# A change to a kernel

A Trainium2 kernel in raw Bass. Each change is traced through the code before it is run; then its result is given, and at the end why.

## The kernel

This version passes the check below. Parts that the changes do not touch are left out, as marked.

~~~python
import numpy as np
import concourse.bass as bass
from concourse import mybir
from contextlib import ExitStack
F32 = mybir.dt.float32
F32R = mybir.dt.float32r
BF16 = mybir.dt.bfloat16
U32 = mybir.dt.uint32
F16 = mybir.dt.float16
ALU = mybir.AluOpType
ACT = mybir.ActivationFunctionType
AX_X = mybir.AxisListType.X
P = 128
HEADS = 16
MASKED = -1e30
# ... lines 16 to 20 left out
        self.n, self.parity = n, parity
def due(window, slot, slots, items, first, span=1):
    n, parity = window
    for back in range(BACK + 1):
        k = slot + slots * back - first
        if 0 <= k < span:
            at = n - back if back else n
            if not isinstance(at, int) or 0 <= at < items:
                yield Item(at, (parity - back) % 2), k
def after_first(steps):
    return [(item, k) for item, k in steps if not (isinstance(item.n, int) and item.n == 0)]
def wait_for(eng, sem, per, item, c):
    if isinstance(item.n, int):
        if per * item.n + c > 0:
            eng.wait_ge(sem, per * item.n + c)
    else:
        eng.wait_ge(sem, item.n * per + c if c else item.n * per)
def wait_for_all(eng, *waits):
    values = []
    for sem, per, item, c in waits:
# ... lines 41 to 44 left out
    for (sem, _, item, _), value in zip(waits, values):
        if not isinstance(item.n, int) or value > 0:
            eng.wait_ge(sem, value)
def run_windows(eng, items, emit, peeled=BACK):
    for w in range(peeled):
        emit((w, w % 2))
    with eng.Fori(0, (items - peeled) // 2) as pair:
        for parity in range(2):
# ... lines 53 to 59 stand in the diff
    HD = D // HEADS
    QT = S // P
    VW = 3 * HD + 2
    SLOTS = 12 * GROUPS
    SCALE = float(HD) ** -0.5
# ... lines 65 to 71 left out
    OUT = LIN + 4
    MAX_AT = LIN + 25
# ... lines 74 to 81 left out
    MAX_UNITS = [(0, (0, 1, 2, 3)), (1, (0, 1)), (1, (2, 3)), (2, (0,)), (2, (1,)), (2, (2,)), (2, (3,)),
                 (3, (0,)), (3, (1,)), (3, (2,)), (3, (3,))]
    NMAX = len(MAX_UNITS)
    ST_UNITS = [((0, 0),), ((1, 0), (3, 3 * P)), ((2, 0),)]
# ... lines 86 to 91 stand in the diff
        def sb(name, shape, dt):
            return stack.enter_context(nc.sbuf_tensor(name, shape, dt))
        def sem(name):
            return stack.enter_context(nc.semaphore(name))
        with ExitStack() as place:
            place.enter_context(nc.sbuf_tensor("first_at", [P, 4, KT, S], F32))
# ... lines 98 to 102 left out
        prob_lo = sb("prob_lo", [P, 4, S], F16)
        W = {w: sb(f"w{w}", [P, 2, KT, D], F32R) for w in "vkq"}
        heads = sb("heads", [P, GROUPS, 2, 4, S], F32R)
        raw = sb("raw", [P, RAW, D], F32)
# ... lines 107 to 130 stand in the diff
        lo_done = sem("lo_done")
        lin_step = sem("lin_step")
# ... lines 133 to 144 stand in the diff
        rows_loaded = [sem(f"rows_loaded{i}") for i in range(2)]
        st_done = sem("st_done")
        exp_done = sem("exp_done")
# ... lines 148 to 154 stand in the diff
        firsts = {"v": W["v"], "c": acts["c"], "k": W["k"], "q": W["q"]}
        def first_split(kind, split_chunk):
            g = [f for f, _ in FIRST].index(kind)
            for j in range(KT):
# ... lines 159 to 161 left out
        def _(sp):
            sources = {"v": weights["v"], "c": cT[0], "k": weights["k"], "q": weights["q"]}
            for g, (kind, _) in enumerate(FIRST):
                for j in range(KT):
                    sp.dma_start(first[:, g, j, :], sources[kind][j * P:(j + 1) * P, :]
                                 ).then_inc(first_loaded[g * KT + j], 16)
# ... lines 168 to 176 stand in the diff
                if isinstance(item.n, int):
                    return a[item.n, j * P:(j + 1) * P, :]
                return a[bass.ds(sp.snap(item.n), 1), j * P:(j + 1) * P, :].rearrange("a p s -> (a p) s")
            def emit(window):
                for s in range(SLOTS):
# ... lines 182 to 188 stand in the diff
                            wait_for_all(sp, (lin_out, len(UNITS), item, UNITS.index(("q", t)) + 1),
# ... lines 190 to 196 left out
                    for j in range(KT):
# ... lines 198 to 201 left out
                        for item, _ in after_first(due(window, s, SLOTS, B, X_LOAD + 2 * j)):
                            src = source(xT, item, j)
                            wait_for_all(sp, (lo_done, NCHUNK, item, chunk_of("c", j) + 1))
                            sp.dma_start(raw[:, j, :], src).then_inc(raw_loaded[j], 16)
                    for t in range(GROUPS):
                        for item, _ in due(window, s, SLOTS, B, PV_AT + 12 * t + 14):
                            f = t * P
                            if isinstance(item.n, int):
# ... lines 210 to 219 stand in the diff
                            both = heads[96:98, t, 0, :, :].bitcast(F32).rearrange("p h (q a n) -> p (h q) a n",
# ... lines 221 to 224 left out
            run_windows(sp, B, emit)
# ... lines 226 to 245 stand in the diff
                        w = ST_WIDTH[k % 3]
                        wait_for(pool, exp_done, SLOTS, item, k + 1)
                        wait_for(pool, pv_done, SLOTS, item, k + 1 - 4)
                        pool.tensor_tensor(prob_lo[:, k % 4, 0:w], probs[:, k % PROBS, 0:w],
                                           prob_hi[:, k % 4, 0:w], ALU.subtract).then_inc(pl_done, 1)
            run_windows(pool, B, emit)
        @block.scalar
        def _(act):
            def split(item, kind, j):
                wait_for(act, raw_loaded[j], 32, item, 16 if kind == "x" else 0)
                act.activation(acts[kind][:, 0, j, :], raw[:, j, :], ACT.Copy).then_inc(hi_done, 1)
            def split_first(n, src, parts):
                act.wait_ge(first_loaded[n], 16)
                act.activation(parts[:, 0, :], src, ACT.Copy).then_inc(hi_done, 1)
# ... lines 260 to 266 stand in the diff
                        if isinstance(window[0], int) and (window[0], s) == (0, at):
# ... lines 268 to 281 stand in the diff
                        else:
                            for item, _ in due(window, s, SLOTS, B, OUT + 4 * n):
                                wait_for(act, lin_step, SLOTS, item, 4 * n + 4)
                                wait_for(act, heads_loaded[(t - 2) % GROUPS], 192, item, 192 if t > 1 else 0)
# ... lines 286 to 306 left out
        def _(dve):
# ... lines 308 to 311 left out
            def split_first(n, src, parts):
                dve.wait_ge(hi_done, n + 1)
                dve.tensor_tensor(parts[:, 1, :], src, parts[:, 0, :], ALU.subtract).then_inc(lo_done, 1)
# ... lines 315 to 321 stand in the diff
                        if isinstance(window[0], int) and (window[0], s) == (0, at):
                            first_split(kind, split_first)
                    for t in range(GROUPS):
# ... lines 325 to 339 stand in the diff
                                          ).then_inc(rows_ready, 1)
                    for j in range(KT):
                        for item, _ in after_first(due(window, s, SLOTS, B, CTX_SPLIT + 2 * j + 2)):
                            split(item, "c", j)
                        for item, _ in due(window, s, SLOTS, B, X_SPLIT + 2 * j + 2):
# ... lines 345 to 361 stand in the diff
                                                  ).then_inc(v_lo, 1)
                        else:
                            qk = "qk".index(kind)
                            for item, _ in due(window, s, SLOTS, B, OUT + 4 * n):
                                wait_for(dve, kq_hi, len(KQ_INDEX), item, KQ_INDEX[kind, t] + 1)
                                dve.scalar_tensor_tensor(out=stage[:, t % 2, qk, 1, :], in0=lin_ps[:, n % 2, :],
                                                         scalar=bias[kind][:, t:t + 1], in1=stage[:, t % 2, qk, 0, :],
                                                         op0=ALU.add, op1=ALU.subtract).then_inc(lin_out, 1)
                    for t in range(GROUPS):
                        for item, k in due(window, s, SLOTS, B, MAX_AT + 12 * t, 12):
                            if k < NMAX:
                                q, hs = MAX_UNITS[k]
                                n = NMAX * t + k
# ... lines 375 to 413 stand in the diff
                n = NMAX * t + k
                if k == 0:
# ... lines 416 to 424 stand in the diff
                for n, (kind, t) in enumerate(UNITS):
                    a = acts["x" if kind == "q" else "c"]
                    for item, j in due(window, s, SLOTS, B, LIN + 4 * n, 4):
                        first = isinstance(item.n, int) and item.n == 0
                        if n == 0 and first:
                            pe.wait_ge(lo_done, KT + j + 1)
# ... lines 431 to 451 left out
            def transposed_scores(window, s, opens):
                for item, k in due(window, s, SLOTS, B, ST_AT, SLOTS):
# ... lines 454 to 458 left out
                    for m, (kt, at) in enumerate(ST_UNITS[c]):
                        w = S - kt * P
                        last = pe.matmul(st_ps[:, k % 2, at:at + w], heads[0:98, t, 1, i, kt * P:(kt + 1) * P],
                                         heads[0:98, t, 0, i, kt * P:S], start=(opens and m == 0), stop=not opens,
                                         skip_group_check=True)
                    if not opens:
                        last.then_inc(st_done, 1)
            def values(window, s):
                for item, k in due(window, s, SLOTS, B, PV_AT, SLOTS):
                    h, c = k // 3, k % 3
# ... lines 469 to 475 stand in the diff
                            col = at + (q - kt) * P
                            o = o_ps[:, h % 2, q * VW:(q + 1) * VW]
                            v = V[:, item.parity, kt, h, :]
                            pe.matmul(o[:, 0:3 * HD + 1], prob_hi[:, k % 4, col:col + P], v[:, 0:3 * HD + 1],
                                      start=(k % 3 == 0 and q == 0), stop=False, skip_group_check=True)
                            last = pe.matmul(o[:, HD:3 * HD + 1], prob_lo[:, k % 4, col:col + P],
                                             v[:, HD:3 * HD + 1], start=False, stop=(c == 2),
                                             skip_group_check=True)
                    last.then_inc(pv_done, 1)
            def masks(window, s, opens):
                for item, k in due(window, s, SLOTS, B, ST_AT, SLOTS):
                    unit = ST_UNITS[k % 3]
# ... lines 488 to 495 stand in the diff
                for s in range(SLOTS):
# ... lines 497 to 502 left out
                    else:
                        values(window, s)
                        masks(window, s, True)
                        transposed_scores(window, s, False)
# ... lines 507 to 513 stand in the diff
    def __init__(self, nc, stack, d, ff):
        self.RAW, self.U, self.bytes = 4, 2, 0
        with ExitStack() as place:
            def sb(name, shape):
                self.bytes += 4 * int(np.prod(shape[1:]))
                return place.enter_context(nc.sbuf_tensor(name, shape, F32))
            self.raw = sb("raw2", [P, self.RAW, d])
            self.o_in = sb("o_in", [P, self.U, d])
# ... lines 522 to 527 stand in the diff
        self.x_loaded = stack.enter_context(nc.semaphore("x_loaded"))
        self.front_loaded = stack.enter_context(nc.semaphore("front_loaded"))
        self.back_loaded = stack.enter_context(nc.semaphore("back_loaded"))
    def load_blocks(self, sp, u, rows, loaded):
        for b in range(P // 32):
            src = rows.rearrange("(a t) (j b f) -> b t j a f", t=32, f=32, b=P // 32)[b]
            dst = self.o_in[32 * b:32 * b + 32, u, :].rearrange("t (j a f) -> t j a f", f=32, a=P // 32)
            sp.dma_start(dst, src).then_inc(loaded[u], 16)
    def load_tokens(self, sp, ctx_rows, x):
# ... lines 537 to 543 stand in the diff
            sp.dma_start(self.raw[:, n, :], wo[n * P:(n + 1) * P, :]).then_inc(self.raw_loaded[n], 16)
        for names, loaded in ((FRONT_VECTORS, self.front_loaded), (BACK_VECTORS, self.back_loaded)):
            for v in names:
# ... lines 547 to 552 stand in the diff
    KT, FT = D // P, FF // P
    U = early.U
    T = U * P
    CHUNKS = N // T
    SLOTS = FT
# ... lines 558 to 561 left out
    OTR = 2
    PROJ = 5
# ... lines 564 to 571 left out
    RAW = early.RAW
    PEELED = 4
    with ExitStack() as stack:
        def sb(name, shape, dt):
            return stack.enter_context(nc.sbuf_tensor(name, shape, dt))
# ... lines 577 to 583 stand in the diff
        Wo = sb("Wo", [P, 2, KT, D], F32R)
        W1 = sb("W1", [P, 2, KT, FF], F32R)
        W2 = sb("W2", [P, 2, FT, D], F32R)
        turned = sb("turned", [P, 2, 2, KT, T], F32R)
        block_turned = sb("block_turned", [P, KT, P], F32)
        x1 = sb("x1", [P, 2, U, D], F32)
# ... lines 590 to 595 stand in the diff
        sd = sb("sd", [P, 2, U], F32)
        ve = sb("ve", [P, 2, U], F32)
        rs = sb("rs", [P, 2, 3, U], F32)
        acc = stack.enter_context(nc.psum_tensor("acc", [P, 2, U, 512], F32))
        h_ps = stack.enter_context(nc.psum_tensor("h_ps", [P, 2, 512], F32))
# ... lines 601 to 606 stand in the diff
        x1_loaded = [sem(f"x1_loaded{u}") for u in range(U)]
# ... lines 608 to 636 left out
        def split_slot(n):
            return OTR + 1 if n < KT else PROJ + (n - KT) * 3 // 4
        def weights_due(window, slot):
            if isinstance(window[0], int) and window[0] < BACK:
# ... lines 641 to 646 stand in the diff
            for i in range(2):
                sp.wait_ge(early.stored[i], all_stored)
            def token_rows(a, item):
                if isinstance(item.n, int):
                    return a[item.n * T:(item.n + 1) * T, :]
                return a[bass.ds(sp.snap(item.n * T), T), :]
            def emit(window):
                for s in range(SLOTS):
# ... lines 655 to 670 left out
                    for item, _ in due(window, s, SLOTS, CHUNKS, STORE):
                        dst = token_rows(out, item).rearrange("(u p) n -> p u n", p=P)
                        wait_for_all(sp, (ln_out[1], U, item, U))
                        sp.dma_start(dst, y[:, :, :]).then_inc(y_stored, 16)
            run_windows(sp, CHUNKS, emit, PEELED)
# ... lines 676 to 688 stand in the diff
                            if isinstance(item.n, int) and item.n == 0:
                                pool.wait_ge(back_loaded, 16 * len(BACK_VECTORS))
                            t = x1[:, item.parity, u, :]
                            pool.tensor_tensor(t, t, vec["b2"][:, :], ALU.add).then_inc(b2_added, 1)
            run_windows(pool, CHUNKS, emit, PEELED)
        @block.scalar
        def _(act):
# ... lines 696 to 698 left out
            def emit(window):
                for s in range(SLOTS):
                    for kind, at in ((0, OTR), (1, X1_TURN)):
                        for u in range(U):
                            for item, _ in due(window, s, SLOTS, CHUNKS, at + (1 + 2 * u, u)[kind]):
                                n = U * kind + u
                                both = turned[:, item.parity, :, :, u * P:(u + 1) * P]
                                if kind:
                                    wait_for(act, x1_turned, U, item, u + 1)
                                    wait_for(act, proj_done, U, item, U)
# ... lines 709 to 715 stand in the diff
                    for item, _ in due(window, s, SLOTS, CHUNKS, NORM1):
                        root(0, item)
                    for item, _ in due(window, s, SLOTS, CHUNKS, RES2 + 1):
# ... lines 719 to 725 stand in the diff
                        act.activation(hf[:, f % 2, :], h_ps[:, f % 2, 0:T], ACT.Relu,
                                       bias=b1c[:, f:f + 1])
                        act.activation(hs[:, f % 4, 0, :], h_ps[:, f % 2, 0:T], ACT.Relu,
                                       bias=b1c[:, f:f + 1]).then_inc(h_out, 1)
            run_windows(act, CHUNKS, emit, PEELED)
        @block.vector
        def _(dve):
# ... lines 733 to 745 left out
            def normalise(norm, item, tiles):
# ... lines 747 to 756 left out
                dve.tensor_tensor(z, r, t, ALU.mult).then_inc(ln_root[norm], 1)
                wait_for(dve, ln_root[norm], 1, item, 1)
                for u, tile in enumerate(tiles):
                    wait_for(dve, ln_scaled[norm], U, item, u + 1)
# ... lines 761 to 769 stand in the diff
                                wait_for(dve, (early.o_loaded, x1_loaded)[kind][u], 64, item, 64)
                                wait_for(dve, turned_lo, 2 * U, item, U * kind + u)
                                dve.transpose(block_turned[:, :, :].bitcast(U32),
                                              o_in[:, u, :].bitcast(U32).rearrange("p (k t) -> p k t", t=P)
                                              ).then_inc((ctx_turned, x1_turned)[kind], 1)
                    for kind, at in ((0, OTR), (1, X1_TURN)):
                        for u in range(U):
                            for item, _ in due(window, s, SLOTS, CHUNKS, at + (1 + 2 * u, u)[kind]):
                                n = U * kind + u
                                wait_for(dve, turned_hi, 2 * U, item, n + 1)
# ... lines 780 to 785 stand in the diff
                        dve.tensor_tensor(dst[:, 1, :], raw[:, n % RAW, :], dst[:, 0, :], ALU.subtract
                                          ).then_inc(w_lo, 1)
# ... lines 788 to 819 left out
        @block.tensor
# ... lines 821 to 831 stand in the diff
                                for m, (aa, aw) in enumerate(((0, 0), (0, 1), (1, 0))):
                                    last = pe.matmul(front[:, u, :], turned[:, item.parity, aa, j, u * P:(u + 1) * P],
                                                     Wo[:, aw, j, :], start=(j == 0 and m == 0),
# ... lines 835 to 864 left out
def build(nc, a, out):
    tokens, d = a["x"].shape
    ctx_rows = nc.dram_tensor("ctx_rows", [tokens, d], F32, kind="Internal").ap()
    vectors = {v: a[v] for v in FRONT_VECTORS + BACK_VECTORS}
# ... lines 869 to 876 stand in the diff
    from concourse.bass_utils import run_bass_kernel_spmd
    def given(name):
        return np.asarray(inputs[name])
    def columns(v):
        return v.reshape(-1, P).T
    x, ctx = given("x"), given("ctx_1024")
    b, s, d = x.shape
    w = {n: given("L0_xattn_" + n) for n in ("Wq", "Wk", "Wv", "Wo", "W1", "W2", "bq", "bk", "bv", "bo", "b1", "b2",
# ... lines 885 to 891 stand in the diff
    for name in INPUTS:
# ... lines 893 to 898 left out
~~~

## The check

Each version is built for the chip and then run in the instruction-level simulator with its race detector on. The run must end, and the outputs must be finite and agree with the reference within bounds. A version can fail by a data race, a semaphore race, a deadlock, NaN or inf, wrong values, a read of memory that it has not written, or a refusal by the build. The simulator fills memory that was never written with NaN and refuses most reads of bytes that still belong to an earlier tile. The race detector takes semaphore waits and drains, with what follows from them, as order. Queue order serves between TensorE's matmuls and transposes, except in the row-tile case below; on another engine it does not order a compute instruction's write after an earlier compute instruction's read, whatever the distance. It also counts as data races, when nothing orders them, two engines on one PSUM bank and 32-partition quadrant, reads included; two matmuls from different row tiles of one tiling mode into one bank and quadrant; and two Pool instructions in which different Q7 cores both read or both write the same 16 partitions, the cores being counted from each operand's start partition. A wait on an engine's compute instruction covers its earlier compute instructions. Most reads of SBUF or PSUM bytes last written under another tensor's name are refused, padding included.

## Change 1, to the kernel above

~~~diff
--- before.py
+++ after.py
@@ -53,7 +53,7 @@
             emit((pair * 2 + (peeled + parity), parity))
     for w in range(items, items + BACK):
         emit((w, w % 2))
-def attention(nc, xT, cT, weights, biases, bv, ctx_rows, stored, load_early):
+def attention(nc, xT, cT, weights, biases, ctx_rows, stored, load_early):
     B, D, S = xT.shape
     KT = D // P
     GROUPS = HEADS // 4
@@ -86,6 +86,7 @@
     ST_WIDTH = [4 * P, 4 * P, 2 * P]
     FIRST = [("v", None), ("c", None), ("k", LIN + 1), ("q", LIN + 5)]
     NCHUNK = 2 * KT
+    CONSTS = 5 + 6 + 3 + 2
     RAW = KT
     PROBS = 4
     with ExitStack() as stack:
@@ -107,24 +108,23 @@
         vf = sb("vf", [P, D], F32)
         V = sb("V", [P, 2, QT, HEADS, VW], BF16)
         maxima = sb("maxima", [P, 2, QT, 4], F32)
-        negmax = sb("negmax", [P, QT, 4], F32)
         negmax_parts = sb("negmax_parts", [P, 2, 4, QT], F32)
         rows = sb("rows", [P, 2, 32], F32)
         osum = sb("osum", [P, QT, HD], F32)
-        den = sb("den", [P, QT], F32)
-        rden = sb("rden", [P, QT], F32)
         onorm = sb("onorm", [P, 2, QT, 4, HD], F32)
         bias = {"k": sb("bk", [P, GROUPS], F32), "q": sb("bq", [P, GROUPS], F32)}
-        bvb = sb("bvb", [P, D], F32)
         identb = sb("identb", [P, P], BF16)
-        mask_q = sb("mask_q", [P, S], BF16)
+        mask_q = sb("mask_q", [P, 2, P], BF16)
+        mask_q0 = sb("mask_q0", [P, 4, P], BF16)
         mask_k = sb("mask_k", [P, 2, P], BF16)
+        mask_k0 = sb("mask_k0", [P, 1, P], BF16)
         lin_ps = stack.enter_context(nc.psum_tensor("lin_ps", [P, 2, 512], F32))
         max_ps = stack.enter_context(nc.psum_tensor("max_ps", [P, 2, 512], F32))
         st_ps = stack.enter_context(nc.psum_tensor("st_ps", [P, 2, 512], F32))
         o_ps = stack.enter_context(nc.psum_tensor("o_ps", [P, 2, 512], F32))
         consts = sem("consts")
         const_loaded = sem("const_loaded")
+        first_rows = sem("first_rows")
         first_loaded = [sem(f"first_loaded{i}") for i in range(KT * len(FIRST))]
         raw_loaded = [sem(f"raw_loaded{i}") for i in range(RAW)]
         hi_done = sem("hi_done")
@@ -133,12 +133,10 @@
         kq_hi = sem("kq_hi")
         lin_out = sem("lin_out")
         v_hi = sem("v_hi")
-        v_rest = sem("v_rest")
         v_mid = sem("v_mid")
         v_lo = sem("v_lo")
         heads_loaded = [sem(f"heads_loaded{t}") for t in range(GROUPS)]
         max_done = sem("max_done")
-        max_passed = sem("max_passed")
         max_read = sem("max_read")
         neg_step = sem("neg_step")
         rows_ready = sem("rows_ready")
@@ -148,7 +146,6 @@
         pl_done = sem("pl_done")
         pv_done = sem("pv_done")
         o_step = sem("o_step")
-        o_read = sem("o_read")
         o_out = sem("o_out")
         def chunk_of(kind, j):
             return {"c": 3 * KT, "x": 4 * KT}[kind] + j
@@ -168,9 +165,10 @@
                 if kind == "c":
                     for w in "kq":
                         sp.dma_start(bias[w][:, :], biases[w]).then_inc(const_loaded, 16)
-                    sp.dma_start(bvb[:, :], bv.rearrange("(a n) -> a n", a=1).to_broadcast([P, D])
-                                 ).then_inc(const_loaded, 16)
                 if kind == "k":
+                    sp.wait_ge(consts, 1)
+                    sp.dma_start(ctx_rows.rearrange("(b s) d -> b s d", s=S)[:, 0, :],
+                                 onorm[0:B, 0, :, :, :].rearrange("p q h d -> p (q h d)")).then_inc(first_rows, 16)
                     for i in range(KT):
                         sp.dma_start(raw[:, i, :], xT[0, i * P:(i + 1) * P, :]).then_inc(raw_loaded[i], 16)
             def source(a, item, j):
@@ -182,7 +180,7 @@
                     if isinstance(window[0], int) and (window[0], s) == (B + 1, EARLY):
                         sp.wait_ge(lin_step, SLOTS * B)
                         for i in range(2):
-                            sp.wait_ge(stored[i], 16 * GROUPS // 2)
+                            sp.wait_ge(stored[i], 32 * GROUPS // 2)
                         load_early(sp)
                     for t in range(GROUPS):
                         for item, _ in due(window, s, SLOTS, B, GROUP_READY[t]):
@@ -210,10 +208,11 @@
                                 dst = ctx_rows[item.n * S:(item.n + 1) * S, f:f + P]
                             else:
                                 dst = ctx_rows[bass.ds(sp.snap(item.n * S), S), f:f + P]
+                            dst = dst.rearrange("(q p) n -> p q n", p=P)
+                            src = onorm[:, t % 2, :, :, :].rearrange("p q h d -> p q (h d)")
                             wait_for_all(sp, (o_out, HEADS, item, 4 * t + 4))
-                            sp.dma_start(dst.rearrange("(q p) n -> p q n", p=P),
-                                         onorm[:, t % 2, :, :, :].rearrange("p q h d -> p q (h d)")
-                                         ).then_inc(stored[t % 2], 16)
+                            sp.dma_start(dst[1:P, 0, :], src[1:P, 0, :]).then_inc(stored[t % 2], 16)
+                            sp.dma_start(dst[:, 1:QT, :], src[:, 1:QT, :]).then_inc(stored[t % 2], 16)
                     for t in range(GROUPS):
                         for item, _ in due(window, s, SLOTS, B, ROW_AT + 12 * t):
                             wait_for_all(sp, (rows_ready, GROUPS, item, t + 1))
@@ -226,20 +225,26 @@
         @block.gpsimd
         def _(pool):
             zeros = vf[:, 0:P // 2].bitcast(BF16)
+            pool.memset(onorm[0:B, 0, :, :, :].rearrange("p q h d -> p (q h d)"), 0.0).then_inc(consts, 1)
             pool.memset(vf[:, 0:P // 2], 0.0).then_inc(consts, 1)
-            pool.wait_ge(consts, 1)
+            pool.wait_ge(consts, 2)
             pool.memset(heads[96:98, :, 1, :, :].bitcast(F32), 1.0).then_inc(consts, 1)
-            pool.wait_ge(consts, 2)
+            pool.wait_ge(consts, 3)
             pool.memset(V[:, :, :, :, 3 * HD:VW], 1.0).then_inc(consts, 1)
-            pool.wait_ge(consts, 3)
+            pool.wait_ge(consts, 4)
             pool.affine_select(out=identb[:, :], in_=zeros, compare_op=ALU.not_equal, fill=1.0,
                                base=0, pattern=[[-1, P]], channel_multiplier=1).then_inc(consts, 1)
-            pool.memset(mask_q[:, 0:S - P], 0.0).then_inc(consts, 1)
-            pool.affine_select(out=mask_q[:, S - P:S], in_=zeros, compare_op=ALU.is_gt, fill=MASKED,
-                               base=0, pattern=[[-1, P]], channel_multiplier=1).then_inc(consts, 1)
-            for i in range(2):
-                pool.affine_select(out=mask_k[:, i, :], in_=zeros, compare_op=ALU.is_gt, fill=MASKED,
-                                   base=0, pattern=[[1, P]], channel_multiplier=-1).then_inc(consts, 1)
+            for tile, n in ((mask_q, 2), (mask_q0, 4)):
+                for i in range(n):
+                    pool.affine_select(out=tile[:, i, :], in_=zeros, compare_op=ALU.is_gt, fill=MASKED,
+                                       base=0, pattern=[[-1, P]], channel_multiplier=1).then_inc(consts, 1)
+            for tile, n in ((mask_k, 2), (mask_k0, 1)):
+                for i in range(n):
+                    pool.affine_select(out=tile[:, i, :], in_=zeros, compare_op=ALU.is_gt, fill=MASKED,
+                                       base=0, pattern=[[1, P]], channel_multiplier=-1).then_inc(consts, 1)
+            pool.wait_ge(consts, CONSTS - 2)
+            pool.memset(mask_q0[0:1, :, 0:1], 0.0).then_inc(consts, 1)
+            pool.memset(mask_k0[0:1, :, 0:1], 0.0).then_inc(consts, 1)
             def emit(window):
                 for s in range(SLOTS):
                     for item, k in due(window, s, SLOTS, B, ST_AT, SLOTS):
@@ -260,7 +265,7 @@
             for kind, at in FIRST:
                 if at is None:
                     first_split(kind, split_first)
-            act.wait_ge(const_loaded, 48)
+            act.wait_ge(const_loaded, 32)
             def emit(window):
                 for s in range(SLOTS):
                     for kind, at in FIRST:
@@ -268,14 +273,14 @@
                             first_split(kind, split_first)
                     for n, (kind, t) in enumerate(UNITS):
                         if kind == "v":
+                            for item, _ in due(window, s, SLOTS, B, OUT + 4 * n):
+                                wait_for(act, lin_step, SLOTS, item, 4 * n + 4)
+                                wait_for(act, pv_done, SLOTS, item, 1 - SLOTS)
+                                act.activation(V[:, item.parity, t, :, HD:2 * HD],
+                                               lin_ps[:, n % 2, :].rearrange("p (h d) -> p h d", d=HD), ACT.Copy
+                                               ).then_inc(v_hi, 1)
                             for item, _ in due(window, s, SLOTS, B, OUT + 4 * n + 1):
                                 wait_for(act, lin_out, len(UNITS), item, n + 1)
-                                wait_for(act, pv_done, SLOTS, item, 1 - SLOTS)
-                                act.activation(V[:, item.parity, t, :, HD:2 * HD],
-                                               vf[:, :].rearrange("p (h d) -> p h d", d=HD), ACT.Copy
-                                               ).then_inc(v_hi, 1)
-                            for item, _ in due(window, s, SLOTS, B, OUT + 4 * n + 3):
-                                wait_for(act, v_rest, QT, item, t + 1)
                                 act.activation(V[:, item.parity, t, :, 2 * HD:3 * HD],
                                                vf[:, :].rearrange("p (h d) -> p h d", d=HD), ACT.Copy
                                                ).then_inc(v_mid, 1)
@@ -315,7 +320,7 @@
             for kind, at in FIRST:
                 if at is None:
                     first_split(kind, split_first)
-            dve.wait_ge(const_loaded, 48)
+            dve.wait_ge(const_loaded, 32)
             def emit(window):
                 for s in range(SLOTS):
                     for kind, at in FIRST:
@@ -325,15 +330,13 @@
                         for item, _ in due(window, s, SLOTS, B, ROW_AT + 12 * t):
                             wait_for(dve, max_read, NMAX * GROUPS, item, NMAX * (t + 1))
                             wait_for(dve, rows_ready, GROUPS, item, t)
-                            dve.tensor_scalar(negmax[:, :, :], maxima[:, t % 2, :, :], -1e28, -1.0, ALU.max, ALU.mult
-                                              ).then_inc(neg_step, 1)
-                            wait_for(dve, neg_step, 3 * GROUPS, item, 3 * t + 1)
-                            by_head = negmax[:, :, :].rearrange("p q h -> p h q")
+                            by_head = maxima[:, t % 2, :, :].rearrange("p q h -> p h q")
                             hi, lo = negmax_parts[:, 0, :, :], negmax_parts[:, 1, :, :]
-                            dve.tensor_copy(hi.bitcast(F32R), by_head).then_inc(neg_step, 1)
-                            wait_for(dve, neg_step, 3 * GROUPS, item, 3 * t + 2)
-                            dve.tensor_tensor(lo.bitcast(F32R), by_head, hi, ALU.subtract).then_inc(neg_step, 1)
-                            wait_for(dve, neg_step, 3 * GROUPS, item, 3 * t + 3)
+                            dve.tensor_scalar(hi.bitcast(F32R), by_head, -1.0, None, ALU.mult).then_inc(neg_step, 1)
+                            wait_for(dve, neg_step, 2 * GROUPS, item, 2 * t + 1)
+                            dve.scalar_tensor_tensor(out=lo.bitcast(F32R), in0=by_head, scalar=-1.0, in1=hi,
+                                                     op0=ALU.mult, op1=ALU.subtract).then_inc(neg_step, 1)
+                            wait_for(dve, neg_step, 2 * GROUPS, item, 2 * t + 2)
                             wait_for(dve, rows_loaded[t % 2], 128, item, 64 * (t // 2))
                             dve.transpose(rows[:, t % 2, :].bitcast(U32),
                                           negmax_parts[:, :, :, :].rearrange("p c h q -> p (c h q)").bitcast(U32)
@@ -345,17 +348,14 @@
                             split(item, "x", j)
                     for n, (kind, t) in enumerate(UNITS):
                         if kind == "v":
+                            vr = vf[:, :].rearrange("p (h d) -> p h d", d=HD)
                             for item, _ in due(window, s, SLOTS, B, OUT + 4 * n):
-                                wait_for(dve, lin_step, SLOTS, item, 4 * n + 4)
+                                wait_for(dve, v_hi, QT, item, t + 1)
                                 wait_for(dve, v_lo, QT, item, t)
-                                dve.tensor_tensor(vf[:, :], lin_ps[:, n % 2, :], bvb[:, :], ALU.add
+                                dve.tensor_tensor(vr, lin_ps[:, n % 2, :].rearrange("p (h d) -> p h d", d=HD),
+                                                  V[:, item.parity, t, :, HD:2 * HD], ALU.subtract
                                                   ).then_inc(lin_out, 1)
-                            vr = vf[:, :].rearrange("p (h d) -> p h d", d=HD)
                             for item, _ in due(window, s, SLOTS, B, OUT + 4 * n + 2):
-                                wait_for(dve, v_hi, QT, item, t + 1)
-                                dve.tensor_tensor(vr, vr, V[:, item.parity, t, :, HD:2 * HD], ALU.subtract
-                                                  ).then_inc(v_rest, 1)
-                            for item, _ in due(window, s, SLOTS, B, OUT + 4 * n + 3):
                                 wait_for(dve, v_mid, QT, item, t + 1)
                                 dve.tensor_tensor(V[:, item.parity, t, :, 0:HD], vr,
                                                   V[:, item.parity, t, :, 2 * HD:3 * HD], ALU.subtract
@@ -375,39 +375,34 @@
                                 if k == 0:
                                     wait_for(dve, rows_ready, GROUPS, item, t - 1)
                                 wait_for(dve, max_done, NMAX * GROUPS, item, n + 1)
-                                dve.sem_inc(max_passed, 1)
                                 w = P * (q + 1)
-                                for a, h in enumerate(hs):
-                                    scores = max_ps[:, (MAX_AT + 12 * t + k) % 2, a * w:(a + 1) * w]
-                                    last = dve.tensor_tensor_reduce(
-                                        out=scores, in0=scores,
-                                        in1=mask_q[:, S - w:S], scale=1.0, scalar=MASKED, op0=ALU.add, op1=ALU.max,
-                                        accum_out=maxima[:, t % 2, q, h:h + 1])
-                                last.then_inc(max_read, 1)
+                                scores = max_ps[:, (MAX_AT + 12 * t + k) % 2, 0:len(hs) * w]
+                                dve.tensor_reduce(maxima[:, t % 2, q, hs[0]:hs[0] + len(hs)],
+                                                  scores.rearrange("p (h n) -> p h n", n=w), AX_X, ALU.max
+                                                  ).then_inc(max_read, 1)
                     for h in range(HEADS):
                         t, i = h // 4, h % 4
                         o = o_ps[:, h % 2, 0:QT * VW].rearrange("p (q w) -> p q w", w=VW)
                         for item, _ in due(window, s, SLOTS, B, PV_AT + 3 * h + 3):
                             wait_for(dve, pv_done, SLOTS, item, 3 * h + 3)
                             wait_for(dve, o_out, HEADS, item, h)
-                            dve.tensor_scalar(den[:, :], o[:, :, 3 * HD], 1e-30, None, ALU.max).then_inc(o_step, 1)
                             dve.tensor_reduce(osum[:, :, :],
                                               o[:, :, 0:3 * HD].rearrange("p q (c d) -> p q d c", c=3),
-                                              AX_X, ALU.add).then_inc(o_read, 1)
-                            wait_for(dve, o_step, 2 * HEADS, item, 2 * h + 1)
-                            dve.reciprocal(rden[:, :], den[:, :]).then_inc(o_step, 1)
+                                              AX_X, ALU.add).then_inc(o_step, 1)
+                            dve.reciprocal(o[:, :, 3 * HD], o[:, :, 3 * HD]).then_inc(o_step, 1)
                         for item, _ in due(window, s, SLOTS, B, PV_AT + 3 * h + 4):
-                            wait_for(dve, o_read, HEADS, item, h + 1)
                             wait_for(dve, o_step, 2 * HEADS, item, 2 * h + 2)
                             if i == 0:
-                                wait_for(dve, stored[t % 2], 32, item, 16 * (t // 2))
+                                wait_for(dve, stored[t % 2], 64, item, 32 * (t // 2))
+                                if t == 0 and isinstance(item.n, int) and item.n == 0:
+                                    dve.wait_ge(first_rows, 16)
                             dve.tensor_tensor(onorm[:, t % 2, :, i, :], osum[:, :, :],
-                                              rden[:, :].unsqueeze(2).to_broadcast([P, QT, HD]), ALU.mult
+                                              o[:, :, 3 * HD].unsqueeze(2).to_broadcast([P, QT, HD]), ALU.mult
                                               ).then_inc(o_out, 1)
             run_windows(dve, B, emit)
         @block.tensor
         def _(pe):
-            pe.wait_ge(consts, 8)
+            pe.wait_ge(consts, CONSTS)
             def scores_for_max(item, t, k):
                 q, hs = MAX_UNITS[k]
                 bank = (MAX_AT + 12 * t + k) % 2
@@ -416,9 +411,12 @@
                     wait_for(pe, heads_loaded[t], 192, item, 192)
                 wait_for(pe, max_read, NMAX * GROUPS, item, (n, n - 2)[k] if k < 2 else n - 1)
                 w = P * (q + 1)
+                last_tiles = max_ps[:, bank, 0:len(hs) * w].rearrange("p (h n) -> p h n", n=w)[:, :, w - P:w]
+                pe.matmul(last_tiles, identb[:, :], mask_q[:, 0:len(hs), :] if q else mask_q0[:, :, :],
+                          start=True, stop=False, skip_group_check=True)
                 for a, i in enumerate(hs):
                     last = pe.matmul(max_ps[:, bank, a * w:(a + 1) * w], heads[0:96, t, 0, i, q * P:(q + 1) * P],
-                                     heads[0:96, t, 1, i, 0:w], start=(a == 0), stop=(a == len(hs) - 1),
+                                     heads[0:96, t, 1, i, 0:w], start=False, stop=(a == len(hs) - 1),
                                      skip_group_check=True)
                 last.then_inc(max_done, 1)
             def linear(window, s):
@@ -469,7 +467,7 @@
                     if k == 0:
                         wait_for(pe, v_lo, QT, item, QT)
                     if c == 0:
-                        wait_for(pe, o_read, HEADS, item, h - 1)
+                        wait_for(pe, o_out, HEADS, item, h - 1)
                     wait_for(pe, pl_done, SLOTS, item, k + 1)
                     for m, (kt, at) in enumerate(ST_UNITS[c]):
                         for q in range(kt, QT):
@@ -488,8 +486,8 @@
                     tiles = st_ps[:, k % 2, :].rearrange("p (c n) -> p c n", n=P)[:, 0:KT:unit[-1][1] // P or KT, :]
                     if opens:
                         wait_for(pe, exp_done, SLOTS, item, k + 1 - 2)
-                    last = pe.matmul(tiles, identb[:, :], mask_k[:, 0:len(unit), :], start=opens, stop=not opens,
-                                     skip_group_check=True)
+                    last = pe.matmul(tiles, identb[:, :], mask_k[:, 0:len(unit), :] if k % 3 else mask_k0[:, :, :],
+                                     start=opens, stop=not opens, skip_group_check=True)
                     if not opens:
                         last.then_inc(st_done, 1)
             def emit(window):
@@ -507,7 +505,7 @@
                         linear(window, s)
                         maximum_scores(window, s)
             run_windows(pe, B, emit)
-        return 16 * B * GROUPS // 2
+        return 32 * B * GROUPS // 2
 FRONT_VECTORS = ("bo", "g1", "be1")
 BACK_VECTORS = ("b2", "g2", "be2")
 class Early:
@@ -522,6 +520,7 @@
             self.x_in = sb("x_in", [P, self.U, d])
             self.vec = {v: sb("vec_" + v, [P, d]) for v in FRONT_VECTORS + BACK_VECTORS}
             self.b1c = sb("b1c", [P, ff // P])
+            self.bvc = sb("bvc", [P, d // P])
         self.stored = [stack.enter_context(nc.semaphore(f"stored{i}")) for i in range(2)]
         self.raw_loaded = [stack.enter_context(nc.semaphore(f"w_loaded{i}")) for i in range(self.RAW)]
         self.o_loaded = [stack.enter_context(nc.semaphore(f"o_loaded{u}")) for u in range(self.U)]
@@ -537,7 +536,7 @@
         for u in range(self.U):
             self.load_blocks(sp, u, ctx_rows[u * P:(u + 1) * P, :], self.o_loaded)
         sp.dma_start(self.x_in[:, :, :], x.rearrange("(u p) n -> p u n", p=P)).then_inc(self.x_loaded, 16)
-    def load(self, sp, ctx_rows, x, wo, b1, vectors):
+    def load(self, sp, ctx_rows, x, wo, b1, bv, vectors):
         T = self.U * P
         self.load_tokens(sp, ctx_rows[0:T, :], x[0:T, :])
         for n in range(self.RAW):
@@ -547,6 +546,7 @@
                 sp.dma_start(self.vec[v][:, :], vectors[v].rearrange("(a n) -> a n", a=1).to_broadcast([P, x.shape[1]])
                              ).then_inc(loaded, 16)
         sp.dma_start(self.b1c[:, :], b1).then_inc(self.front_loaded, 16)
+        sp.dma_start(self.bvc[:, :], bv).then_inc(self.front_loaded, 16)
 def feed(nc, ctx_rows, all_stored, x, wo, w1, w2, early, out):
     N, D = x.shape
     FF = w1.shape[1]
@@ -577,7 +577,7 @@
         def sem(name):
             return stack.enter_context(nc.semaphore(name))
         sb("early", [P, early.bytes], mybir.dt.uint8)
-        raw, o_in, x_in, vec, b1c = early.raw, early.o_in, early.x_in, early.vec, early.b1c
+        raw, o_in, x_in, vec, b1c, bvc = early.raw, early.o_in, early.x_in, early.vec, early.b1c, early.bvc
         raw_loaded, o_loaded, x_loaded = early.raw_loaded, early.o_loaded, early.x_loaded
         front_loaded, back_loaded = early.front_loaded, early.back_loaded
         x1_rows = nc.dram_tensor("x1_rows", [T, D], F32, kind="Internal").ap()
@@ -590,6 +590,7 @@
         hf = sb("hf", [P, 2, T], F32)
         hs = sb("hs", [P, 4, 2, T], F32R)
         y = sb("y", [P, U, D], F32)
+        bo_row0 = sb("bo_row0", [P, D], F32)
         stats = sb("stats", [P, 2, U, 6], F32)
         mv = sb("mv", [P, 2, U, 2], F32)
         gate = sb("gate", [P, 2, 1], F32)
@@ -601,6 +602,10 @@
         front = stack.enter_context(nc.psum_tensor("front", [P, 2, 512], F32))
         w_hi = sem("w_hi")
         w_lo = sem("w_lo")
+        bv_hi = sem("bv_hi")
+        bv_lo = sem("bv_lo")
+        bv_done = sem("bv_done")
+        bo_step = sem("bo_step")
         bo_added = sem("bo_added")
         ctx_turned = sem("ctx_turned")
         x1_stored = [sem(f"x1_stored{u}") for u in range(U)]
@@ -641,6 +646,8 @@
                 return [n for n in range(len(chunks)) if split_slot(n) == slot + SLOTS * window[0]]
             return []
         LNS = 2 * U + 5
+        BV_AT = PROJ - 1
+        bv_parts = turned[:, 1, :, :, 0:P]
         block = stack.enter_context(nc.Block())
         @block.sync
         def _(sp):
@@ -676,13 +683,14 @@
             sp.wait_ge(y_stored, 16 * CHUNKS)
         @block.gpsimd
         def _(pool):
-            pool.wait_ge(front_loaded, 16 * (len(FRONT_VECTORS) + 1))
+            pool.wait_ge(bo_step, 3)
             def emit(window):
                 for s in range(SLOTS):
                     for u in range(U):
                         for item, _ in due(window, s, SLOTS, CHUNKS, ADD_BO + u):
                             wait_for(pool, x_loaded, 16, item, 16)
-                            pool.tensor_tensor(x_in[:, u, :], x_in[:, u, :], vec["bo"][:, :], ALU.add
+                            added = vec["bo"] if u or item.parity else bo_row0
+                            pool.tensor_tensor(x_in[:, u, :], x_in[:, u, :], added[:, :], ALU.add
                                                ).then_inc(bo_added, 1)
                         for item, _ in due(window, s, SLOTS, CHUNKS, X1_TURN + u):
                             wait_for(pool, x1_stored[u], 16, item, 16)
@@ -709,7 +717,13 @@
                                 else:
                                     wait_for(act, ctx_turned, U, item, u + 1)
                                     wait_for(act, h_done, FT, item, -FT)
+                                    if isinstance(item.n, int) and item.n == 1:
+                                        act.wait_ge(bv_done, 1)
                                 act.activation(both[:, 0, :, :], block_turned[:, :, :], ACT.Copy).then_inc(turned_hi, 1)
+                    if isinstance(window[0], int) and (window[0], s) == (0, OTR + 1):
+                        act.wait_ge(front_loaded, 16 * (len(FRONT_VECTORS) + 2))
+                        act.activation(bv_parts[:, 0, :, :], bvc[:, :].unsqueeze(2).to_broadcast([P, KT, P]), ACT.Copy
+                                       ).then_inc(bv_hi, 1)
                     for n in weights_due(window, s):
                         act.wait_ge(raw_loaded[n % RAW], 16 * (n // RAW + 1))
                         act.activation(chunks[n][1][:, 0, :], raw[:, n % RAW, :], ACT.Copy).then_inc(w_hi, 1)
@@ -719,7 +733,7 @@
                         root(1, item)
                     for item, f in due(window, s, SLOTS, CHUNKS, FFN1, FT):
                         if isinstance(item.n, int) and item.n == 0 and f == 0:
-                            act.wait_ge(front_loaded, 16 * (len(FRONT_VECTORS) + 1))
+                            act.wait_ge(front_loaded, 16 * (len(FRONT_VECTORS) + 2))
                         wait_for(act, h_done, FT, item, f + 1)
                         wait_for(act, h_lo, FT, item, f + 1 - 2)
                         wait_for(act, ffn_done, FT, item, f + 1 - 4)
@@ -761,9 +775,17 @@
                     dve.scalar_tensor_tensor(out=tile, in0=tile, scalar=z[:, u:u + 1],
                                              in1=vec[f"be{norm + 1}"][:, :], op0=ALU.mult, op1=ALU.add
                                              ).then_inc(ln_out[norm], 1)
-            dve.wait_ge(front_loaded, 16 * (len(FRONT_VECTORS) + 1))
+            dve.wait_ge(front_loaded, 16 * (len(FRONT_VECTORS) + 2))
             def emit(window):
                 for s in range(SLOTS):
+                    if isinstance(window[0], int) and (window[0], s) == (0, BV_AT + 1):
+                        dve.wait_ge(bv_done, 1)
+                        dve.tensor_tensor(bo_row0[:, :], front[:, 1, :], vec["bo"][:, :], ALU.add).then_inc(bo_step, 1)
+                        dve.wait_ge(bo_step, 1)
+                        dve.tensor_copy(bo_row0[0:1, :], vec["bo"][0:1, :]).then_inc(bo_step, 1)
+                        dve.wait_ge(bo_step, 2)
+                        dve.tensor_tensor(vec["bo"][:, :], front[:, 1, :], vec["bo"][:, :], ALU.add
+                                          ).then_inc(bo_step, 1)
                     for kind, at in ((0, OTR), (1, X1_TURN)):
                         for u in range(U):
                             for item, _ in due(window, s, SLOTS, CHUNKS, at + (2 * u, u)[kind]):
@@ -780,6 +802,10 @@
                                 both = turned[:, item.parity, :, :, u * P:(u + 1) * P]
                                 dve.tensor_tensor(both[:, 1, :, :], block_turned[:, :, :], both[:, 0, :, :], ALU.subtract
                                                   ).then_inc(turned_lo, 1)
+                    if isinstance(window[0], int) and (window[0], s) == (0, OTR + 1):
+                        dve.wait_ge(bv_hi, 1)
+                        dve.tensor_tensor(bv_parts[:, 1, :, :], bvc[:, :].unsqueeze(2).to_broadcast([P, KT, P]),
+                                          bv_parts[:, 0, :, :], ALU.subtract).then_inc(bv_lo, 1)
                     for n in weights_due(window, s):
                         dve.wait_ge(w_hi, n + 1)
                         dst = chunks[n][1]
@@ -821,11 +847,21 @@
         def _(pe):
             def emit(window):
                 for s in range(SLOTS):
+                    if isinstance(window[0], int) and (window[0], s) == (0, BV_AT):
+                        pe.wait_ge(bv_lo, 1)
+                        pe.wait_ge(w_lo, KT)
+                        for j in range(KT):
+                            for m, (aa, aw) in enumerate(((0, 0), (0, 1), (1, 0))):
+                                last = pe.matmul(front[:, 1, :], bv_parts[:, aa, j, :], Wo[:, aw, j, :],
+                                                 start=(j == 0 and m == 0), stop=(j == KT - 1 and m == 2))
+                        last.then_inc(bv_done, 1)
                     for u in range(U):
                         for item, half in due(window, s, SLOTS, CHUNKS, PROJ + 2 * u, 2):
                             if half == 0:
                                 wait_for(pe, turned_lo, 2 * U, item, u + 1)
                                 wait_for(pe, res_done, U, item, u + 1 - U)
+                                if u == 1 and isinstance(item.n, int) and item.n == 0:
+                                    pe.wait_ge(bo_step, 3)
                                 if isinstance(item.n, int) and item.n == 0:
                                     pe.wait_ge(w_lo, KT)
                             for j in range(half * KT // 2, (half + 1) * KT // 2):
@@ -869,8 +905,8 @@
     with ExitStack() as stack:
         early = Early(nc, stack, d, a["W1"].shape[1])
         all_stored = attention(nc, a["xT"], a["cT"], {w: a["W" + w] for w in "vkq"}, {w: a["b" + w] for w in "kq"},
-                               a["bv"], ctx_rows, early.stored,
-                               lambda sp: early.load(sp, ctx_rows, a["x"], a["Wo"], a["b1"], vectors))
+                               ctx_rows, early.stored,
+                               lambda sp: early.load(sp, ctx_rows, a["x"], a["Wo"], a["b1"], a["bv"], vectors))
         feed(nc, ctx_rows, all_stored, a["x"], a["Wo"], a["W1"], a["W2"], early, out)
 def kernel(**inputs):
     import concourse.bacc as bacc
@@ -885,7 +921,7 @@
                                              "ln1_g", "ln1_b", "ln2_g", "ln2_b")}
     layout = {"xT": x.transpose(0, 2, 1), "cT": ctx.transpose(0, 2, 1), "x": x.reshape(b * s, d),
               "Wq": w["Wq"], "Wk": w["Wk"], "Wv": w["Wv"], "Wo": w["Wo"], "W1": w["W1"], "W2": w["W2"],
-              "bq": columns(w["bq"]), "bk": columns(w["bk"]), "bv": w["bv"], "b1": columns(w["b1"]),
+              "bq": columns(w["bq"]), "bk": columns(w["bk"]), "bv": columns(w["bv"]), "b1": columns(w["b1"]),
               "bo": w["bo"], "g1": w["ln1_g"], "be1": w["ln1_b"], "b2": w["b2"], "g2": w["ln2_g"], "be2": w["ln2_b"]}
     nc = bacc.Bacc("TRN2", target_bir_lowering=False, num_devices=1, dynamic_dma_scratch_size=2048)
     arrays, args = {}, {}
~~~

### Trace

1. The hunks, in order.
   - `attention` loses `bv`. `CONSTS` = 16 is added.
   - `negmax`, `den`, `rden` and `bvb` go. `mask_q` changes shape; `mask_q0`, `mask_k0` and `first_rows` appear.
   - `v_rest`, `max_passed` and `o_read` go.
   - SP sends zeros from `onorm` to row 0 of every sequence. Each store becomes two DMAs, and the `stored` counts double.
   - Pool builds the constants anew.
   - The V split reads `lin_ps` directly on ScalarE and then VectorE.
   - The maxima are negated without a clamp. Masks for the maxima come from PE and a `tensor_reduce` reads them.
   - The reciprocal is taken in place in `o_ps`.
   - `Early` gains `bvc`.
   - `feed` gains `bo_row0`, `bv_hi/lo/done`, `bo_step` and a product into `front[:, 1]`.
   - The host passes `columns(bv)`.

2. Constants. Increments are `onorm` 1, `vf` 2, `heads` 3, V 4, `identb` 5, six `mask_q`/`mask_q0` to 11, three `mask_k`/`mask_k0` to 14, and two memsets to 16. `wait_ge(consts, CONSTS - 2)` is 14, so both one-row memsets follow the selects they overwrite. PE waits for 16. Can SP's `wait_ge(consts, 1)` be met by the `vf` memset? Both come from Pool, and a wait on its instruction covers earlier ones, so value 1 means the `onorm` memset. The two memsets start at partition 0, so cores match. The `heads` memset, starting at 96, has waits 2 and 3 on either side.

3. Mask meaning. `mask_q` keeps zero where p - j > 0, so query 0 had no key. `mask_q0[0:1, :, 0:1] = 0` opens key 0 for query 0, and `mask_k0[0:1, :, 0:1] = 0` does it in the transposed scores. `k % 3 == 0` is `ST_UNITS[0]`, key tile 0, one tile wide, matching `mask_k0[:, :, :]`. Query 0 then has a finite maximum and a denominator above 0. Every other row has at least one key, so dropping the clamps at -1e28 and 1e-30 gives no 1/0.

4. Zero rows in DRAM. `onorm[0:B, 0]` is QT*4*HD = 512 floats with D = 512, S = 512 (a bank-wide score row, HD = 32). The stores skip only p = 0 of q = 0. DVE overwrites `onorm[:, 0]` first at item 0, t = 0, i = 0, behind `dve.wait_ge(first_rows, 16)`. Does the early read of `ctx_rows` row 0 follow the zero DMA? SP's stores wait on `o_out`, which follows that DVE wait, and `load_early` follows on SP. Ordered.

5. Store counts. Per item each `stored[i]` gets two groups of two DMAs, 64. DVE waits 64·n + 32·(t//2): 0 at t = 0, 32 at t = 2, 64 for item 1. Each is the total of everything issued, so a partial completion cannot stand in. Early wait is 64, final is 64·B. They agree.

6. Maxima on PE. After the `max_read` wait, the identity matmul with `start=True` clears the bank and writes the last 128 columns of each head. With q = 1, w = 256, two heads: columns 128..255 and 384..511. The score matmuls use `start=False`: by the Trainium skill's PSUM page on `has_written`, they add where the bit is set and overwrite where it is clear, so columns 0..127 receive plain scores. For q = 0, four tiles match `mask_q0`; q = 2, 3 use one tile. K = 96 and K = 128 both need the full array height, so no row-tile clash.

7. DVE on maxima. The reduce output is `hs[0]:hs[0]+len(hs)`; the tuples are contiguous. `neg_step` now has two increments per group, waits 2t+1 and 2t+2. `hi` = -max rounded, `lo` = -max - hi. The wait on `rows_ready` t protects the reuse of `negmax_parts`, and `rows_ready` t-1 at k = 0 protects `maxima[:, t % 2]`.

8. Output heads. The reduce reads columns 0..95 and the reciprocal rewrites column 96 in fp32, legal on VectorE in PSUM. `o_step` 2h+2 covers both before the multiply, which has one PSUM input. Does PE overwrite column 96 before the multiply reads it? The PE wait is now `o_out` h-1, meaning head h-2 is multiplied, and it owns the same bank. `osum` reuse waits for `o_out` h. No cycle: head h-2 finishes without head h.

9. V path. ScalarE waits `lin_step` 4n+4 and `pv_done` SLOTS·(n-1)+1, so V of item n-2 is free. It increments `v_hi`. DVE waits `v_hi` t+1 before reading the same bank, so the two readers never overlap. DVE increments `lin_out`, ScalarE writes the middle part, `v_mid` releases `v_lo`, and `v_lo` t guards `vf`. Every arrow points forward. The Pool's zero reads of `vf` finish before PE passes 16, hence before DVE writes it.

10. Bias counts and space. `const_loaded` 32 is two DMAs. `front_loaded` is 3 + `b1c` + `bvc` = 5, 80, and all printed waits say +2. `bvc` adds 16 bytes and `early.bytes` counts it. The attention side shrinks. In `feed`, `bo_row0` adds 2 KiB; FF is not printed, so the total cannot be formed.

11. The product bv·Wo. ScalarE at slot 3 of window 0 writes hi into `turned[:, 1, :, :, 0:P]` after `front_loaded` 80; DVE writes lo after `bv_hi`. PE at slot 4 waits `bv_lo` and `w_lo` 4, whose splits sit at slot 3. All 128 rows of `front[:, 1]` are written. DVE at slot 5 waits `bv_done`. Can PE's projection u = 1 overwrite the bank? It starts at slot 7 behind `bo_step` 3; u = 0 uses the other bank. Item 1's turned write waits `bv_done`. DVE waits for nothing from Pool before slot 5, and Pool waits only `bo_step` 3, so no ring forms.

12. `bo_row0`. It is written whole, then row 0 is restored from the unaltered `bo` after `bo_step` 1; `bo` is rewritten after 2. T = 256 and S = 512, so sequence starts fall on even chunks, u = 0, partition 0: `vec["bo"] if u or item.parity else bo_row0` chooses that. Zero attention rows thus get plain `bo`, others bv·Wo + `bo`, as softmax weights sum to 1.

13. Weighing. No fault follows from the printed lines. The riskiest access is the temporary use of `turned` parity 1 and `front` bank 1, closed by `act.wait_ge(bv_done, 1)` and `pe.wait_ge(bo_step, 3)`. What remains open is feed space and lines left out. The forecast is a pass.

Verdict before the run: it passes the check (chance of passing: 84 in 100).

### Result

The version failed with a data race.

~~~text
RaceCondition: Single-core race (core 0)
WRITE(bo_row0) without proper synchronization with prior op READ(onorm) that updates stored0 to 1024, but this WRITE only waited on stored0 >= 992. The prior op is SDMA packets on HWDGE queue of SP (qSPDynamicHW) engines 0,1,2,3,4,5,6,7,8,9,10,11,12,13,14,15 (#1313 on engine 0).
Prior Instruction I-827 :  SP DMACopy out=[dt.float32@ctx_rows_set+3997952:[[512, 128], [65536, 3], [1, 128]]] in=[dt.float32@onorm_set+128:[[1024, 128], [128, 3], [1, 128]]] queue=qSPDynamicHW mode=Copy oob_is_err=True cce_op=AluOpType.bypass single_packet=False ant_dge_precooked=True  update:S[stored0]+=16
Current Instruction I-10210 : DVE TensorTensor wait:S[bv_done]>=1 out=[dt.float32@bo_row0_set:[[512, 128], [1, 512]]] in=[dt.float32@front_set+512:[[1024, 128], [1, 512]], dt.float32@vec_bo_set:[[512, 128], [1, 512]]] op=AluOpType.add  update:S[bo_step]++1
~~~

## Trying a fix

The write is DVE's whole-tile `tensor_tensor` into `bo_row0`; the prior operation is an SP store still reading `onorm[:, 0, 1:QT]`. Both names evidently cover the same SBUF bytes. The store's completion brings `stored0` to 1024, which is 64 · 16. DVE's last wait on that semaphore, in the output-head loop at item 15, t = 2, is 64 · 15 + 32 = 992, so the final pair is uncounted. SP waits for `all_stored` in `feed`, but the early loads precede that wait, and `bv_done` follows only from them. The new `bo_row0` write at `BV_AT + 1` set this off. DVE must see both `stored` semaphores at `all_stored` before writing; DVE's last wait on `stored[1]` is also 992. Waiting beside this write leaves earlier splits free and orders DVE's later writes too.

~~~diff
--- before.py
+++ after.py
@@ -780,4 +780,6 @@
                 for s in range(SLOTS):
                     if isinstance(window[0], int) and (window[0], s) == (0, BV_AT + 1):
+                        for i in range(2):
+                            dve.wait_ge(early.stored[i], all_stored)
                         dve.wait_ge(bv_done, 1)
                         dve.tensor_tensor(bo_row0[:, :], front[:, 1, :], vec["bo"][:, :], ALU.add).then_inc(bo_step, 1)
~~~

Both counts end at 1024 and every store is issued by SP before `feed` begins, so the waits can be met and no ring forms. They cover each read of `onorm` by a store before `bo_row0` is written, and Pool follows through `bo_step`. No space changes. The remaining risk is another engine's write over attention bytes, since `bo_row0` shifts later tiles, or a wrong value in the bias path that the race hid. Chance of passing: 86 in 100.

The patched version passed the check.

The run confirms that full counts of both `stored` semaphores on VectorE close the race; the patched version was not run on a chip. It cures the fault. No run tested whether the `stored[1]` wait is needed, and the message names only `stored0`. VectorE's bias step, and Pool behind `bo_step` 3, now stand behind the last stores. PE could wait instead, before it increments `bv_done`; no run tested that either.

## Why change 1 failed

The deciding rule comes from the message and the Trainium skill's DMA page: only the full completion count shows that a DMA has finished. Before the change `feed` had no `bo_row0`, so this write behind prefetched inputs did not exist. The printed lines show no other guard, so on a chip an unfinished store could send bias values to `ctx_rows`. The value of `EARLY`, which sets how many stores SP issues after the early loads, is in left-out lines. How likely the timing is was not run.

The trace in hindsight. Step 5 had both numbers, 64·n + 32·(t//2) on VectorE and 64·B at the end, and closed with "They agree". The numbers are right, but it did not ask which engine makes the final wait: `sp.wait_ge(early.stored[i], all_stored)` stands in SP's block.

Step 10 looked at `bo_row0` only for size, step 11 tested its chain for a ring, and step 12 looked only at order within the bias step and at values. None asked which tensor held those bytes before. The separate `ExitStack` of `feed`, the `sb("early", ...)` placeholder and the `load_early` call show that memory is reused and that these inputs arrive early. Exact addresses are not printed.

Step 13's "No fault follows from the printed lines" was therefore wrong, and it called the loan of `turned` and `front` the riskiest access. ScalarE's write of `bv_parts` also rests on early loads; the patched version leaves it as it is and passes.

To carry over. When a new write in a later phase depends only on data prefetched during the earlier phase, follow its waits back to the last DMA that reads the reused bytes, on the writing engine itself. A full-count wait on SP orders another engine only if that engine's own chain passes through something issued after it.
